# A change to a kernel

A Trainium2 kernel in raw Bass. Each change is traced through the code before it is run; then its result is given, and at the end why.

## The inputs

From the reference program:

~~~python
kernel_name = 'mk_recurrent_d1_jaxref_r4_699e76'
~~~

The reference program's inputs, by name, type and shape:

~~~text
L0_attn_x: float32 [4, 512, 512]
L0_attn_wq: float32 [2048, 512]
L0_attn_wk: float32 [512, 512]
L0_attn_wv: float32 [512, 512]
L0_attn_wo: float32 [512, 2048]
L0_ffn_gate_w: float32 [512, 1536]
L0_ffn_up_w: float32 [512, 1536]
L0_ffn_down_w: float32 [1536, 512]
L0_ffn_gate_scale: float32 [1536]
L0_ffn_up_scale: float32 [1536]
L0_ffn_down_scale: float32 [512]
~~~

## The kernel

This version passes the check below. Parts that the changes do not touch are left out, as marked.

~~~python
from contextlib import ExitStack
import concourse.bass as bass
from concourse import mybir
F32 = mybir.dt.float32
F32R = mybir.dt.float32r
BF16 = mybir.dt.bfloat16
I32 = mybir.dt.int32
ALU = mybir.AluOpType
ACT = mybir.ActivationFunctionType
P = 128
NB, S, D = 4, 512, 512
H, HKV, DH = 16, 4, 128
FF = 1536
EPS = 1e-5
KT = D // P
# ... lines 16 to 18 left out
HG = H // HKV
PT = 1 + HG
ROT = DH // 2
HALF = S // 2
BLOCKS = [(2, 0, 2, 2, 2), (2, 2, 2, 2, 2), (3, 0, HG, 3, 1), (0, 0, HG, 1, 1), (1, 0, HG, 1, 1), (0, 0, HG, 0, 1)]
NBL = len(BLOCKS)
OTILES = [(slice(0, 2), slice(HALF, S)), (slice(2, 4), slice(HALF, S)),
          (slice(0, HG), slice(P, 2 * P)), (slice(0, HG), slice(0, P))]
ODONE = [2, 2, 4, 5]
OF_BLOCK = [0, 1, None, 2, 2, 3]
NOT = len(OTILES)
LAG = 3
VD = HALF // P
QD = HG // 2
SC = QD
NEL = SC + NBL
SRING = 5
# ... lines 36 to 42 left out
LGROUPS = [(0, 2), (2, 4), (4, 8), (8, 12), (12, 16)]
# ... lines 44 to 53 left out
TRING = 3
QK = 1 + HG
# ... lines 56 to 81 left out
def attention_mlp_kernel(nc, x_nat, x_t, attn_w, wv_tab, out_w, mlp_w, scales, rope_tab, decay_tab, q_decay_tab,
                         k_decay_tab, ident_in, out):
    ctx = ExitStack()
    with ctx:
        sem = lambda name: ctx.enter_context(nc.semaphore(name))
# ... lines 87 to 95 left out
        k_decay = sb("k_decay", [P, NG, VD, HG])
# ... lines 97 to 99 left out
        xn0 = sb("xn0", [P, 2, KT, S], F32R)
# ... lines 101 to 113 left out
        aw = sb("aw", [P, 2, PT, KT, P], F32R)
# ... lines 115 to 142 left out
        q_r = sb("q_r", [P, 2, HG, S], F32R)
        k_r = sb("k_r", [P, 2, S], F32R)
        kn_r = sb("kn_r", [P, 2, NQ, Q4, VD], F32R)
        kt_sb = sb("kt_sb", [P, NQ, 2, Q4, VD])
        v_r = sb("v_r", [P, 2, TT, DH], F32R)
        vd_r = sb("vd_r", [P, VD, 2, S], F32R)
        d_sb = sb("d_sb", [P, SRING, S])
        d_r = sb("d_r", [P, SRING, 2, S], F32R)
        decay = sb("decay", [P, HG, 2, P])
        q_decay = sb("q_decay", [P, HG, HALF])
        assert nc.sbuf_base <= gu_end
        st_r = sb("st_r", [P, 2, HG, DH], F32R)
        ow = sb("ow", [P, 2, HG, D], F32R)
        o_r = sb("o_r", [P, 2, HG, S], F32R)
        acc = sb("acc", [P, NB, KT, S])
        fin = stage_all[:].rearrange("p (u t) s -> p u t s", t=2)
        bank = [ctx.enter_context(nc.psum_tensor(f"bank{i}", [P, 512], F32)) for i in range(8)]
        down_ps = bank[0:4]
        gu_ps = bank[4:7]
        sc_ps = bank[0:3]
        o_ps = [bank[3], bank[6], bank[7], bank[3]]
        inter_ps = o_ps[0:2]
        proj_ps = [bank[4], bank[5], bank[0], bank[1], bank[2]]
        out_ps = [bank[4], bank[6], bank[5], bank[4]]
        def st_bank(n):
            return bank[7] if is_first(n) else bank[3]
        def o_bank(i, last):
            return bank[4] if last and i == NOT - 1 else o_ps[i]
        tail_ps = [bank[5], bank[0], bank[3], bank[1], bank[2], bank[6]]
        SHORT = 4
        ON_DVE = (3, 5)
        TAIL = [(0, slice(HALF, S)), (1, slice(HALF, S)), (2, slice(0, S)), (3, slice(0, S)), (0, slice(0, HALF)), (1, slice(0, HALF))]
        def tail_in(u):
            return tail_sb[:, :, u, :]
        def proj_bank(n, tile):
            return ([bank[4], bank[5], bank[6], bank[4], bank[5]] if is_first(n) else proj_ps)[tile]
# ... lines 179 to 184 left out
        def xn_of(s):
            return xn12[:, s - 1] if s in (1, 2) else xn0[:]
# ... lines 187 to 204 left out
        aw_hi = sem("aw_hi"); aw_lo = sem("aw_lo"); ow_hi = sem("ow_hi"); ow_lo = sem("ow_lo")
        proj_d = sem("proj_d"); turned = sem("turned"); rot_d = sem("rot_d"); qk_sum = sem("qk_sum")
        qk_hi = sem("qk_hi"); qk_lo = sem("qk_lo")
# ... lines 208 to 214 left out
        score_d = sem("score_d"); decayed = sem("decayed"); q_decayed = sem("q_decayed")
        d_hi = sem("d_hi"); d_lo = sem("d_lo"); d_used = sem("d_used"); st_hi = sem("st_hi"); st_lo = sem("st_lo")
        o_hi = sem("o_hi"); o_lo = sem("o_lo"); out_d = sem("out_d"); acc_d = sem("acc_d")
        fin_p = sem("fin_p"); fin_d = sem("fin_d")
        last_lo = sem("last_lo"); pre_p = sem("pre_p"); pre_d = sem("pre_d")
        tail_out = sem("tail_out"); tail_acc = sem("tail_acc"); tail_p = sem("tail_p"); tail_d = sem("tail_d")
# ... lines 221 to 223 left out
        def ready(m, down=False):
# ... lines 225 to 227 left out
        def slot(e):
            return (e + VD) % SRING
        def prior(n, e):
            return n * NEL + (e - SRING + 1 if e >= SRING else e + SRING - NEL + 1 if e < NEL - SRING else e - NEL + 1)
# ... lines 232 to 242 left out
        def _(sp):
            def load_x(i):
                if i >= 3 * TT:
                    sp.wait_ge(stats_d, i - 1)
                elif i >= XRING:
                    sp.wait_ge(ln_t, i - XRING + 1)
                sp.dma_start(stage[:, NAT[i], :], x_nat[ORDER[i // TT], :, i % TT, :]).then_inc(x_in[NAT[i]], 16)
            def load_xt(s, k):
                if s == 2 and k < 2:
                    sp.wait_ge(ln_t, 2 * TT)
                elif s == 2:
                    sp.wait_ge(stats_d, 2 * TT + k - 1)
                elif k < 2:
# ... lines 256 to 258 left out
                sp.dma_start(stage[:, TURNED[s][k], :], x_t[k, :, bass.ts(ORDER[s], S)]).then_inc(xt_in[k], 16)
# ... lines 260 to 272 left out
            def load_w(m):
                if m >= WRING:
                    sp.wait_ge(w_ready, ready(m - WRING, down=True))
# ... lines 276 to 279 left out
            def spill_last(i):
                a, k = i // 2, i % 2 * 2
                sp.wait_ge(ln_lo, NB * TT)
                sp.dma_start(xn_dram[ORDER[NB - 1], :, a, k:k + 2, :], xn0[:, a, k:k + 2, :].bitcast(F32)).then_inc(xn_out, 16)
            def store_gates(s):
                for d in range(KT):
                    sp.wait_ge(gate_d, s * KT + d + 1)
                    sp.dma_start(g_dram[d, :, bass.ts(ORDER[s], S)], gout[:, d, :]).then_inc(gate_out, 16)
# ... lines 288 to 290 left out
            def load_aw(g):
                sp.dma_start(stage[:, 0:PT, :], attn_w[g]).then_inc(aw_in, 16)
# ... lines 293 to 358 left out
            for s in (2, 3):
                store_gates(s - 2)
                for m in range(MT):
# ... lines 362 to 369 left out
                    if (s, m) == AW_AT:
                        sp.wait_ge(ln_lo, NB * TT)
                        sp.dma_start(stage[:, 0:PT, :], attn_w[0]).then_inc(aw_in, 16)
# ... lines 373 to 375 left out
            sp.wait_ge(aw_lo, PT)
            sp.dma_start(stage[:, 0:HG, :], out_w[0]).then_inc(ow_in, 16)
# ... lines 378 to 384 left out
            def load_v(b, g):
                sp.dma_start(v_r[:].bitcast(F32), v_dram[b, g]).then_inc(v_in, 16)
# ... lines 387 to 399 left out
            def load_xn(n, b):
                sp.wait_ge(proj_d, n * PT + PT)
                sp.dma_start(xn0[:].bitcast(F32), xn_dram[b]).then_inc(xn_in, 16)
            def load_fin(b, u):
                if b >= 1:
                    sp.wait_ge(stored[u], 16 * b)
                sp.dma_start(fin[:, u, 0, :], x_t[u, :, bass.ts(b, S)]).then_inc(fin_ld[u], 16)
                sp.dma_start(fin[:, u, 1, :], g_dram[u, :, bass.ts(b, S)]).then_inc(fin_ld[u], 16)
            def store_fin(b, u):
                sp.wait_ge(fin_d, b * KT + u + 1)
                sp.dma_start(out[u, :, bass.ts(b, S)], fin[:, u, 0, :]).then_inc(stored[u], 16)
            def group(g, final):
                for b in range(NB):
# ... lines 413 to 421 left out
                    if final and b == 0:
                        sp.wait_ge(ow_lo, g * HG + HG)
                        for u in range(2):
                            load_fin(b, u)
                    if b == 0 and not final:
                        sp.wait_ge(ow_lo, g * HG + HG)
                        load_aw(g + 1)
                    if b == NB - 1 and not final:
                        sp.wait_ge(aw_lo, g * PT + 2 * PT)
                        sp.dma_start(stage[:, 0:HG, :], out_w[g + 1]).then_inc(ow_in, 16)
                    if not (final and b == NB - 1):
                        move_k(n + 1)
                        sp.wait_ge(d_used, n * NEL + NEL)
# ... lines 435 to 438 left out
                    elif final and b < NB - 1:
# ... lines 440 to 456 left out
            def load_tail(u):
                tokens = slice((NB - 1) * S, NB * S)
                if u == 0:
                    sp.wait_ge(proj_d, NG * NB * PT)
                sp.dma_start(tail_in(u)[:, 0, :], x_t[u, :, tokens]).then_inc(tail_ld[u], 16)
                sp.dma_start(tail_in(u)[:, 1, :], g_dram[u, :, tokens]).then_inc(tail_ld[u], 16)
            def last_stores():
                for k, (u, cols) in enumerate(TAIL):
# ... lines 465 to 467 left out
                    sp.dma_start(out[u, :, (NB - 1) * S + cols.start:(NB - 1) * S + cols.stop],
                                 tail_in(u)[:, 0, cols]).then_inc(tail_stored, 16)
# ... lines 470 to 480 left out
        def _(act):
            def norm_hi(i):
                s, j = divmod(i, TT)
                act.wait_ge(ln_t, i + 1)
                act.copy(xn_of(s)[:, 0, :, bass.ts(j, P)],
# ... lines 486 to 502 left out
            def silu_gate(s, m):
# ... lines 504 to 507 left out
                elif s >= 2:
# ... lines 509 to 529 left out
            def aw_split_hi(g, t):
                act.wait_ge(aw_in, g * 16 + 16)
                act.copy(aw[:, 0, t, :, :], stage[:, t, :]).then_inc(aw_hi, 1)
# ... lines 533 to 535 left out
            def v_round(v):
# ... lines 537 to 540 left out
                if v == 2 * TT:
                    act.wait_ge(w_ready, ready(MT - 1, down=True))
                elif v in (2 * TT + 2, 2 * TT + 3):
                    act.wait_ge(raw_d, v - 2 * TT - 1)
                elif v >= 3 * TT:
# ... lines 546 to 594 left out
            for s in (2, 3):
                for m in range(MT):
# ... lines 597 to 607 left out
                    if s == 3 and AW_FROM <= m < AW_FROM + PT:
# ... lines 609 to 614 left out
            def ow_split_hi(g, h):
# ... lines 616 to 618 left out
                act.copy(ow[:, 0, h, :], stage[:, h, :]).then_inc(ow_hi, 1)
            def qk_round(n, r):
                first = is_first(n)
                act.wait_ge(qk_sum, n * QK + r + 1)
                if not first:
                    act.wait_ge(score_d, n * NBL)
                dst = k_r[:, 0, :] if r == 0 else q_r[:, 0, r - 1, :]
                act.copy(dst, rot1[:, r % RRING, :]).then_inc(qk_hi, 1)
            def turn(n, r):
                first = is_first(n)
                ps = proj_bank(n, r)
                act.wait_ge(proj_d, n * PT + r + 1)
                if r >= RRING:
                    act.wait_ge(qk_sum, n * QK + r - RRING + 1)
                elif r == 0 and not first:
                    act.wait_ge(qk_sum, n * QK)
                act.copy(rot2[0:ROT, r % RRING, :], ps[ROT:, :])
                act.copy(rot2[ROT:, r % RRING, :], ps[0:ROT, :]).then_inc(turned, 1)
            def st_round(n):
                act.wait_ge(state_d, n + 1)
                act.copy(st_r[:, 0, :, :], st_bank(n)[:].rearrange("p (h e) -> p h e", h=HG)).then_inc(st_hi, 1)
            def decayed_round(n, e):
                if e < SC:
                    act.wait_ge(q_decayed, n * HG + 2 * e + 2)
                else:
                    act.wait_ge(decayed, n * NBL + e - SC + 1)
                if e >= SRING:
                    act.wait_ge(d_used, prior(n, e))
                else:
                    if_later(n, lambda: act.wait_ge(d_used, prior(n, e)))
                act.copy(d_r[:, slot(e), 0, :], d_sb[:, slot(e), :]).then_inc(d_hi, 1)
            def projections(n, beside={}):
                for other in beside.get(0, ()):
                    other()
                for r in range(1, QK):
# ... lines 654 to 659 left out
                for other in beside.get(QK, ()):
                    other()
                decayed_round(n, 0)
                qk_round(n, QK - 1)
# ... lines 664 to 670 left out
            def o_round(n, i, last=False):
                act.wait_ge(d_used, n * NEL + SC + ODONE[i] + 1)
# ... lines 673 to 675 left out
                act.copy(o_r[:, 0, hs, qs], o_bank(i, last)[:].rearrange("p (h c) -> p h c", h=hs.stop - hs.start)).then_inc(o_hi, 1)
            def step(n, g, b, start=False, edge=False, final=False, last=False):
# ... lines 678 to 687 left out
                for i in range(2, NOT):
# ... lines 689 to 694 left out
                if edge:
                    beside = {r: [lambda t=t: aw_split_hi(g + 1, t) for t in ts] for r, ts in ((0, (3, 4)),)}
# ... lines 697 to 706 left out
            projections(0, {1: [lambda: fuse_hi(first + 3)], -1: [lambda: fuse_hi(first + 4)],
# ... lines 708 to 710 left out
                            QK: [lambda: fuse_hi(first + 10), lambda: fuse_hi(first + 11)],
# ... lines 712 to 717 left out
        def _(dve):
# ... lines 719 to 721 left out
            def mean_var(grp):
                i0, i1 = LGROUPS[grp]
                dve.wait_ge(stats_d, i1)
                for i in range(i0, i1):
                    dve.bn_aggr(mv[:, i, :], stats[:, i, :]).then_inc(aggr_d, 1)
                dve.wait_ge(aggr_d, i1)
                dve.tensor_scalar(rs[:, 0, i0:i1], mv[:, i0:i1, 1], EPS, None, ALU.add).then_inc(var_d, 1)
            def inv_std(grp):
                i0, i1 = LGROUPS[grp]
                c = 2 * grp + max(0, grp - 3)
                guess = rs[:, 1, i0:i1]
                dve.wait_ge(pow_d, grp + 1)
                dve.tensor_tensor(rs[:, 2, i0:i1], guess, rs[:, 0, i0:i1], ALU.mult).then_inc(newton, 1)
                dve.wait_ge(newton, c + 1)
                dve.scalar_tensor_tensor(out=rs[:, 3, i0:i1], in0=rs[:, 2, i0:i1], scalar=-0.5, in1=guess,
                                         op0=ALU.mult, op1=ALU.mult).then_inc(newton, 1)
                dve.wait_ge(newton, c + 2)
                done = rstd_d if i1 <= 2 * TT else newton
                dve.scalar_tensor_tensor(out=rstd[:, i0:i1], in0=rs[:, 3, i0:i1], scalar=1.5, in1=guess,
                                         op0=ALU.add, op1=ALU.mult).then_inc(done, 1)
# ... lines 742 to 744 left out
                if i0 >= 3 * TT:
                    dve.wait_ge(row_t, 1)
                dve.tensor_copy(row_in_sb[:, 0:TT], mv[:, i0:i1, 0]).then_inc(row_src, 1)
                dve.tensor_copy(row_in_sb[:, TT:2 * TT], rstd[:, i0:i1]).then_inc(row_src, 1)
# ... lines 749 to 752 left out
            def norm_lo(i):
                s, j = divmod(i, TT)
                dve.wait_ge(ln_hi, i + 1)
                hi, lo = (xn_of(s)[:, part, :, bass.ts(j, P)] for part in range(2))
# ... lines 757 to 770 left out
            def w_exponent(q):
# ... lines 772 to 776 left out
                if m >= SLABS:
                    dve.wait_ge(w_ready, ready(m - 1, down=True))
                elif m == 1:
                    dve.wait_ge(w_ready, ready(0, down=True) if c0 >= GU else c0 // (KT * P) + 1)
# ... lines 781 to 815 left out
            def vd_mult(x, half):
# ... lines 817 to 824 left out
                for g in (2 * half, 2 * half + 1):
# ... lines 826 to 828 left out
                    dve.tensor_tensor(vd_sb[:, g % 2, :].rearrange("p (h e) -> p h e", h=HG),
                                      v_raw[:, x % 2, g, :].unsqueeze(1).broadcast_to([P, HG, DH]),
                                      k_decay[:, g, j, :].unsqueeze(2).broadcast_to([P, HG, DH]), ALU.mult).then_inc(vd_m, 1)
# ... lines 832 to 837 left out
            def aw_split_lo(g, t):
                dve.wait_ge(aw_hi, g * PT + t + 1)
                dve.tensor_tensor(aw[:, 1, t, :, :],
                                  stage[:, t, :].rearrange("p (k c) -> p k c", k=KT),
                                  aw[:, 0, t, :, :].bitcast(F32), ALU.subtract).then_inc(aw_lo, 1)
# ... lines 843 to 922 left out
            for s in (2, 3):
                for m in range(MT):
# ... lines 925 to 934 left out
                    if s == 3 and AW_FROM <= m < AW_FROM + PT:
                        aw_split_lo(0, m - AW_FROM)
            def ow_split_lo(g, h):
                dve.wait_ge(ow_hi, g * HG + h + 1)
                dve.tensor_tensor(ow[:, 1, h, :], stage[:, h, :], ow[:, 0, h, :].bitcast(F32),
                                  ALU.subtract).then_inc(ow_lo, 1)
            dve.wait_ge(rope_in, 16)
            def rotate(n, r):
                first = is_first(n)
                dve.wait_ge(turned, n * QK + r + 1)
                if r >= RRING:
                    dve.wait_ge(qk_lo, n * QK + r - RRING + 1)
                    if r > RRING:
                        dve.wait_ge(q_decayed, n * HG + r - RRING)
                elif r == 0 and not first:
                    dve.wait_ge(qk_lo, n * QK)
                    dve.wait_ge(q_decayed, n * HG)
                dve.tensor_tensor(rot1[:, r % RRING, :], proj_bank(n, r)[:], rope[:, 0, :], ALU.mult)
                dve.tensor_tensor(rot2[:, r % RRING, :], rot2[:, r % RRING, :], rope[:, 1, :],
                                  ALU.mult).then_inc(rot_d, 1)
            def qk_rest(n, r):
                dve.wait_ge(qk_hi, n * QK + r + 1)
                dst, hi = (k_r[:, 1, :], k_r[:, 0, :]) if r == 0 else (q_r[:, 1, r - 1, :], q_r[:, 0, r - 1, :])
                dve.tensor_tensor(dst, rot1[:, r % RRING, :], hi.bitcast(F32), ALU.subtract).then_inc(qk_lo, 1)
            def q_decay_head(n, h):
# ... lines 960 to 962 left out
                dve.tensor_tensor(d_sb[:, slot(e), bass.ts(h % 2, HALF)], rot1[:, (h + 1) % RRING, HALF:S],
                                  q_decay[:, h, :], ALU.mult).then_inc(q_decayed, 1)
            def turn_k(n):
                dve.wait_ge(qk_lo, n * QK + 1)
                if_later(n, lambda: dve.wait_ge(kn_in, n * 16 * NQ))
                for a in range(2):
                    dve.transpose(kt_sb[:, :, a].rearrange("p c l j -> p j c l"),
                                  k_r[:, a, 0:HALF].bitcast(F32).rearrange("p (j c l) -> p j c l", j=VD, c=NQ)).then_inc(kt_d, 1)
            def st_rest(n):
                dve.wait_ge(st_hi, n + 1)
                dve.tensor_tensor(st_r[:, 1, :, :], st_bank(n)[:].rearrange("p (h e) -> p h e", h=HG),
                                  st_r[:, 0, :, :].bitcast(F32), ALU.subtract).then_inc(st_lo, 1)
            def projections(n, g, tables=None, beside={}, after={}):
                for other in beside.get(0, ()):
                    other()
                for r in range(1, QK):
# ... lines 979 to 984 left out
                    if r == 2 and tables is not None:
# ... lines 986 to 990 left out
                dve.wait_ge(qk_sum, n * QK + QK)
                q_decay_head(n, HG - 1)
                qk_rest(n, QK - 1)
            def decay_block(n, t):
                j, h0, nh, i0, ni = BLOCKS[t]
                e = SC + t
                dve.wait_ge(score_d, n * NBL + t + 1)
# ... lines 998 to 1001 left out
                by_head = lambda ap: ap.rearrange("p (h i c) -> p h i c", h=nh, i=ni)
                dve.tensor_tensor(by_head(d_sb[:, slot(e), :]), by_head(sc_ps[t % TRING][:]),
                                  decay[:, h0:h0 + nh, i0 - j:i0 - j + ni, :], ALU.mult).then_inc(decayed, 1)
            def o_rest(n, i, last=False):
                dve.wait_ge(o_hi, n * NOT + i + 1)
                hs, qs = OTILES[i]
                dve.tensor_tensor(o_r[:, 1, hs, qs], o_bank(i, last)[:].rearrange("p (h c) -> p h c", h=hs.stop - hs.start),
                                  o_r[:, 0, hs, qs].bitcast(F32), ALU.subtract).then_inc(o_lo, 1)
            def accumulate(n, g, b, u):
                dve.wait_ge(out_d, n * KT + KT + u + 1)
                if is_first(g):
# ... lines 1013 to 1021 left out
            def last_rest(n, e):
                dve.wait_ge(d_hi, n * NEL + e + 1)
                dve.tensor_tensor(d_r[:, slot(e), 1, :], d_sb[:, slot(e), :],
                                  d_r[:, slot(e), 0, :].bitcast(F32), ALU.subtract).then_inc(last_lo, 1)
            def short_piece(k):
                u, cols = TAIL[k]
                width = cols.stop - cols.start
                x, gate = tail_in(u)[:, 0, cols], tail_in(u)[:, 1, cols]
                dve.wait_ge(tail_out, k + 1)
                dve.wait_ge(pre_d, k - SHORT + 1)
                dve.tensor_tensor(gate, tail_ps[k][:, 0:width], gate, ALU.mult).then_inc(tail_p, 1)
                dve.wait_ge(tail_p, k + 1)
                dve.tensor_tensor(x, gate, x, ALU.add).then_inc(tail_d, 1)
            def tail_piece(k):
                u, cols = TAIL[k]
                b, width = NB - 1, cols.stop - cols.start
                x, gate = tail_in(u)[:, 0, cols], tail_in(u)[:, 1, cols]
                dve.wait_ge(tail_out, k + 1)
                dve.tensor_tensor(acc[:, b, u, cols], tail_ps[k][:, 0:width], acc[:, b, u, cols],
# ... lines 1041 to 1043 left out
                dve.tensor_tensor(gate, acc[:, b, u, cols], gate, ALU.mult).then_inc(tail_p, 1)
                dve.wait_ge(tail_p, k + 1)
                dve.tensor_tensor(x, gate, x, ALU.add).then_inc(tail_d, 1)
            def step(n, g, b, start=False, edge=False, final=False, last=False):
# ... lines 1048 to 1064 left out
                for i in range(2, NOT):
# ... lines 1066 to 1078 left out
                if edge:
                    beside = {r: [lambda t=t: aw_split_lo(g + 1, t) for t in ts] for r, ts in ((0, (3, 4)),)}
# ... lines 1081 to 1100 left out
        def _(pool):
# ... lines 1102 to 1104 left out
            def power(grp):
                i0, i1 = LGROUPS[grp]
                pool.wait_ge(var_d, grp + 1)
                pool.tensor_tensor(rs[:, 1, i0:i1], rs[:, 0, i0:i1], minus_half[:, 0:i1 - i0], ALU.pow).then_inc(pow_d, 1)
# ... lines 1109 to 1125 left out
            def decayed_rest(n, e):
                pool.wait_ge(d_hi, n * NEL + e + 1)
                pool.tensor_tensor(d_r[:, slot(e), 1, :], d_sb[:, slot(e), :],
                                   d_r[:, slot(e), 0, :].bitcast(F32), ALU.subtract).then_inc(d_lo, 1)
            def projections(n, beside={}):
                for r in range(QK):
                    for other in beside.get(r, ()):
                        other()
                    pool.wait_ge(rot_d, n * QK + r + 1)
                    pool.tensor_tensor(rot1[:, r % RRING, :], rot1[:, r % RRING, :], rot2[:, r % RRING, :],
                                       ALU.add).then_inc(qk_sum, 1)
                for other in beside.get(QK, ()):
# ... lines 1138 to 1146 left out
            def ahead(k):
                u, cols = TAIL[k]
                x, gate = tail_in(u)[:, 0, cols], tail_in(u)[:, 1, cols]
                pool.wait_ge(tail_ld[u], 32)
                pool.tensor_tensor(acc[:, NB - 1, u, cols], acc[:, NB - 1, u, cols], gate, ALU.mult).then_inc(pre_p, 1)
                pool.wait_ge(pre_p, k - SHORT + 1)
                pool.tensor_tensor(x, acc[:, NB - 1, u, cols], x, ALU.add).then_inc(pre_d, 1)
# ... lines 1154 to 1168 left out
            projections(0, {1: [lambda: fuse_rest(first + 2), lambda: fuse_rest(first + 3)],
# ... lines 1170 to 1172 left out
                            QK: [lambda: fuse_rest(first + 11)]})
# ... lines 1174 to 1177 left out
        def _(pe):
            def products(dst, pairs, start=True, stop=True):
                for x, (a, b) in enumerate(pairs):
                    last = pe.matmul(dst, a, b, start=start and x == 0, stop=stop and x == len(pairs) - 1)
                return last
            SPLIT = [(0, 0), (0, 1), (1, 0)]
            def v_part(v, parts, end=len(SPLIT) - 1):
                s, j = divmod(v, TT)
                for x in parts:
                    a, c = SPLIT[x]
                    last = products(v_bank(v)[:], [(xn_of(s)[:, a, k, bass.ts(j, P)], wv[:, c, k, :]) for k in range(KT)],
                                    start=x == 0, stop=x == end)
                return last
            def v_first_high(v):
                pe.wait_ge(ln_hi, v + 1)
                for k in range(KT):
                    if v == 0:
                        pe.wait_ge(wv_hi, k + 1)
                    pe.matmul(v_bank(v)[:], xn_of(0)[:, 0, k, bass.ts(v, P)], wv[:, 0, k, :], start=k == 0, stop=False)
# ... lines 1197 to 1207 left out
            def v_tile(v):
                if v < 2 * TT:
                    pe.wait_ge(ln_lo, v + 1)
                elif v in (2 * TT, 3 * TT):
# ... lines 1212 to 1216 left out
                v_part(v, range(len(SPLIT))).then_inc(v_d, 1)
            def ln_transpose(i):
# ... lines 1219 to 1221 left out
                for k in range(KT):
                    last = pe.transpose(ln_ps(i)[:, bass.ts(k, P)], stage[:, i % XRING, bass.ts(k, P)], ident[:])
                last.then_inc(ln_t, 1)
            def turn_rows(s):
                pe.wait_ge(row_src, 2 * (s - 1))
                if s == 2:
                    pe.wait_ge(v_lo, TT)
                else:
                    pe.wait_ge(row_d, 1)
                pe.transpose(bank[7][0:2 * TT, 0:P], row_in_sb[:], ident[:]).then_inc(row_t, 1)
            def free_bank(q):
                if q >= 3:
                    pe.wait_ge(f_d if (q - 3) % 2 else silu_d, (q - 3) // 2 + 1)
                else:
                    pe.wait_ge(v_lo, q + 1)
            def gate_up_half(u, side, part):
                s, m = UNITS[u]
                return products(gu_ps[(2 * u + side) % 3][:], [(gu_w[:, m, side, k, :], xn_of(s)[:, part, k, :]) for k in range(KT)],
                                start=(part == 0), stop=(part == 1))
            def gate_up(u):
                s, m = UNITS[u]
                for side in range(2):
                    if s == 0:
                        pe.wait_ge(w_ready, 2 * m + side + 1 if m < SLABS else ready(m))
                    elif m == 0:
                        pe.wait_ge(ln_lo, TT * (s + 1))
                    free_bank(2 * u + side)
                    for part in range(2):
                        last = gate_up_half(u, side, part)
                    last.then_inc(gu_done, 1)
            def down(e):
                s, m = divmod(e, MT)
                pe.wait_ge(f_lo, e + 1)
                if s == 0:
                    pe.wait_ge(w_ready, ready(m, down=True))
                if e == 0:
                    pe.wait_ge(v_lo, 2 * TT)
                elif m == 0:
                    pe.wait_ge(gate_d, s * KT)
                for d in range(KT):
                    last = products(down_ps[d][:], [(dn_w[:, m, d, :], fsplit[:, e % FRING, part, :]) for part in range(2)],
                                    start=(m == 0), stop=(m == MT - 1))
                last.then_inc(down_d, 1)
            pe.wait_ge(warm_d, 1)
            warm_up(WARM)
            pe.wait_ge(ident_sem, 16)
            ln_transpose(0)
            ln_transpose(1)
            warm_up(WARM_MORE)
            v_first_high(0)
            v_first_high(1)
            ln_transpose(2)
            ln_transpose(3)
            v_first_low(0)
            v_first_low(1)
            v_first_high(2)
            v_first_high(3)
            v_first_low(2)
            v_first_low(3)
            for v in range(TT):
                v_first_rest(v)
            for i in range(TT, 2 * TT):
                ln_transpose(i)
            for v in range(TT, 2 * TT):
                v_tile(v)
            gate_up(UNIT[0, 0])
            gate_up(UNIT[1, 0])
            for m in range(1, MT):
                gate_up(UNIT[0, m])
                gate_up(UNIT[1, m])
                if m in (5, 9):
                    turn_rows(2 + (m - 5) // 4)
                if m >= FLAG:
                    down(m - FLAG)
            for m in range(MT - FLAG, MT):
                down(m)
            for s in (2, 3):
                for m in range(MT):
                    gate_up(UNIT[s, m])
                    if (s, m) in VT_AT:
                        v_tile(VT_AT[s, m])
                    down((s - 1) * MT + m)
# ... lines 1304 to 1310 stand in the diff
                    pe.wait_ge(f_d, NU - 1)
                elif first and tile == 1:
                    pe.wait_ge(silu_d, NU)
                elif first and tile == 2:
                    pe.wait_ge(f_d, NU)
                elif first:
                    pe.wait_ge(rot_d, tile - 2)
                elif tile == 0:
                    pe.wait_ge(rot_d, n * QK)
# ... lines 1320 to 1327 stand in the diff
                    pe.wait_ge(v_lo, NV)
                else:
                    pe.wait_ge(o_lo, n * NOT)
                pe.wait_ge(vd_in, n * 16 + 16)
                for j in range(VD):
                    last = products(st_bank(n)[:], [(kn_r[:, a, :, :, j].rearrange("p q l -> p (q l)"), vd_r[:, j, c, :]) for a, c in SPLIT],
# ... lines 1334 to 1340 stand in the diff
                    pe.wait_ge(acc_d, n * KT + 2)
                for x in range(QD):
# ... lines 1343 to 1350 stand in the diff
                    project(n, tile, g_edge)
                    for other in beside.get(tile, ()):
                        other()
            def scores(n, t):
                j, h0, nh, i0, ni = BLOCKS[t]
# ... lines 1356 to 1399 stand in the diff
                elif u == 2:
                    pe.wait_ge(rot_d, n * QK + QK + 2)
                elif u == KT - 1:
                    pe.wait_ge(acc_d, n * KT + KT + 1)
                products(out_ps[u][:], [(ow[:, a, h, bass.ts(u, P)], o_r[:, c, h, :])
                                        for h in range(HG) for a, c in SPLIT]).then_inc(out_d, 1)
            def step(n, g, b, start=False, edge=False, final=False, last=False):
                g_edge = g + 1 if edge else None
                if last:
                    for t in range(HEAD, NBL):
                        scores(n, t)
                    for t in range(NBL):
                        times_v(n, t, last=True)
                    last_out_projection(n)
                    return
                for t in range(HEAD, NBL + LAG):
                    if t < NBL:
                        scores(n, t)
                    if t == NBL:
                        project(n + 1, 0, g_edge)
                    if t >= LAG:
                        times_v(n, t - LAG)
                def first_out():
                    pe.wait_ge(o_lo, n * NOT + NOT)
                    if start:
                        pe.wait_ge(ow_lo, g * HG + HG)
                    out_projection(n, g, 0)
                projections(n + 1, g_edge, beside={2: [first_out], 3: [lambda: out_projection(n, g, 1)],
                                                   4: [lambda: scores(n + 1, 0), lambda: out_projection(n, g, 2)]})
                state(n + 1)
                out_projection(n, g, KT - 1)
                for t in range(1, HEAD):
                    scores(n + 1, t)
                inter(n + 1)
            first = (NB - 1) * MT
            project(0, 0, 0)
            down(first)
            project(0, 1, 0)
            down(first + 1)
            down(first + 2)
            project(0, 2, 0)
            down(first + 3)
            down(first + 4)
            project(0, 3, 0)
            down(first + 5)
            down(first + 6)
            project(0, 4, 0)
            for m in range(7, MT):
                down(first + m)
            state(0)
            for t in range(HEAD):
                scores(0, t)
            inter(0)
            run_steps(pe, step)
def is_first(n):
    return isinstance(n, int) and n == 0
def if_later(n, wait):
    if not is_first(n):
        wait()
def _constants():
    import numpy as np
    f = np.float32
    inv = f(1.0) / np.power(f(10000.0), np.arange(0, DH, 2, dtype=f) / f(DH)).astype(f)
    angle = (np.arange(S, dtype=f)[:, None] * inv[None, :]).astype(f).T.astype(np.float64)
    cos, sin = np.cos(angle), np.sin(angle)
    rope = np.stack([np.concatenate([cos, cos]), np.concatenate([-sin, sin])], axis=1).astype(f)
    lam = np.exp2(-8.0 * np.arange(1, H + 1, dtype=np.float64) / H)
    j = np.arange(P)[:, None, None]
    dist = P * np.arange(2)[None, :, None] + np.arange(P)[None, None, :] - j
    table = np.where(dist >= 0, np.exp(-lam[:, None, None, None] * np.maximum(dist, 0)), 0.0)
    decay = table.reshape(NG, HG, P, 2, P).transpose(0, 2, 1, 3, 4).astype(f)
    q_decay = np.exp(-lam[:, None] * np.arange(1, HALF + 1)).reshape(NG, 1, HG, HALF)
    q_decay = np.broadcast_to(q_decay, (NG, P, HG, HALF)).astype(f)
    k_decay = np.exp(-lam[:, None] * np.arange(HALF - 1, -1, -1)).reshape(NG, HG, VD, P).transpose(3, 0, 2, 1).astype(f)
    c = np.ascontiguousarray
    return rope, c(decay), c(q_decay), c(k_decay), np.eye(P, dtype=f)
def kernel(L0_attn_x, L0_attn_wq, L0_attn_wk, L0_attn_wv, L0_attn_wo, L0_ffn_gate_w, L0_ffn_up_w, L0_ffn_down_w,
           L0_ffn_gate_scale, L0_ffn_up_scale, L0_ffn_down_scale):
    import numpy as np
    import concourse.bacc as bacc
# ... lines 1480 to 1484 left out
    wq = np.asarray(L0_attn_wq).reshape(NG, HG, DH, KT, P)
    wk = np.asarray(L0_attn_wk).reshape(NG, 1, DH, KT, P)
    wv_tab = c(np.asarray(L0_attn_wv).reshape(NG * DH, KT, P).transpose(2, 1, 0))
    attn_w = c(np.concatenate([wk, wq], axis=1).transpose(0, 4, 1, 3, 2).reshape(NG, P, PT, KT * P))
    out_w = c(np.asarray(L0_attn_wo).reshape(D, NG, HG, P).transpose(1, 3, 2, 0))
# ... lines 1490 to 1504 left out
~~~

## The check

Each version is built for the chip and then run in the instruction-level simulator with its race detector on. The run must end, and the outputs must be finite and agree with the reference within bounds. A version can fail by a data race, a semaphore race, a deadlock, NaN or inf, wrong values, a read of memory that it has not written, or a refusal by the build. The simulator fills memory that was never written with NaN and refuses most reads of bytes that still belong to an earlier tile.

## Change 1, to the kernel above

~~~diff
--- before.py
+++ after.py
@@ -1304,7 +1304,7 @@
             def project(n, tile, g_edge=None):
                 first = is_first(n)
                 if g_edge is not None:
-                    pe.wait_ge(aw_lo, g_edge * PT + tile + 1)
+                    pe.wait_ge(aw_hi, g_edge * PT + tile + 1)
                 if tile == 0 and not first:
                     pe.wait_ge(xn_in, n * 16)
                 if first and tile == 0:
@@ -1320,8 +1320,12 @@
                     pe.wait_ge(acc_d, n * KT)
                 elif tile >= 2:
                     pe.wait_ge(decayed, n * NBL)
-                products(proj_bank(n, tile)[:], [(aw[:, a, tile, k, :], xn0[:, c, k, :])
-                                            for a, c in SPLIT for k in range(KT)]).then_inc(proj_d, 1)
+                products(proj_bank(n, tile)[:], [(aw[:, 0, tile, k, :], xn0[:, c, k, :]) for c in range(2) for k in range(KT)],
+                         stop=False)
+                if g_edge is not None:
+                    pe.wait_ge(aw_lo, g_edge * PT + tile + 1)
+                products(proj_bank(n, tile)[:], [(aw[:, 1, tile, k, :], xn0[:, 0, k, :]) for k in range(KT)],
+                         start=False).then_inc(proj_d, 1)
             def state(n):
                 pe.wait_ge(kn_in, n * 16 * NQ + 16 * NQ)
                 if is_first(n):
@@ -1334,7 +1338,7 @@
                                     start=(j == 0), stop=(j == VD - 1))
                 last.then_inc(state_d, 1)
             def inter(n):
-                pe.wait_ge(st_lo, n + 1)
+                pe.wait_ge(st_hi, n + 1)
                 if is_first(n):
                     pe.wait_ge(gate_d, NB * KT)
                 else:
@@ -1343,8 +1347,13 @@
                     pe.wait_ge(d_lo, n * NEL + x + 1)
                     tile = inter_ps[x][:].rearrange("p (h c) -> p h c", h=2)
                     for h in range(2):
-                        last = products(tile[:, h, :], [(st_r[:, a, 2 * x + h, :], d_r[:, slot(x), c, bass.ts(h, HALF)])
-                                                        for a, c in SPLIT], start=(h == 0), stop=False)
+                        products(tile[:, h, :], [(st_r[:, 0, 2 * x + h, :], d_r[:, slot(x), c, bass.ts(h, HALF)]) for c in range(2)],
+                                 start=(h == 0), stop=False)
+                    if x == 0:
+                        pe.wait_ge(st_lo, n + 1)
+                    for h in range(2):
+                        last = products(tile[:, h, :], [(st_r[:, 1, 2 * x + h, :], d_r[:, slot(x), 0, bass.ts(h, HALF)])],
+                                        start=False, stop=False)
                     last.then_inc(d_used, 1)
             def projections(n, g_edge=None, skip_first=1, beside={}):
                 for tile in range(skip_first, PT):
@@ -1356,44 +1365,60 @@
                 if t >= TRING:
                     pe.wait_ge(decayed, n * NBL + t - TRING + 1)
                 else:
-                    pe.wait_ge(qk_lo, n * QK + 1 + h0 + nh)
+                    pe.wait_ge(qk_hi, n * QK + 1 + h0 + nh)
+                    pe.wait_ge(qk_lo, n * QK + h0 + nh)
                     if is_first(n):
                         pe.wait_ge(gate_d, (NB - 1) * KT + t + 1)
-                products(sc_ps[t % TRING][:], [(k_r[:, a, bass.ts(j, P)], q_r[:, c, h0:h0 + nh, i0 * P:(i0 + ni) * P])
-                                               for a, c in SPLIT]).then_inc(score_d, 1)
+                keys = [k_r[:, a, bass.ts(j, P)] for a in range(2)]
+                queries = [q_r[:, c, h0:h0 + nh, i0 * P:(i0 + ni) * P] for c in range(2)]
+                products(sc_ps[t % TRING][:], [(keys[0], queries[0]), (keys[1], queries[0])], stop=False)
+                if t < TRING:
+                    pe.wait_ge(qk_lo, n * QK + 1 + h0 + nh)
+                products(sc_ps[t % TRING][:], [(keys[0], queries[1])], start=False).then_inc(score_d, 1)
             def times_v(n, t, last=False):
                 j, h0, nh, i0, ni = BLOCKS[t]
                 e = SC + t
-                pairs = lambda cols: [(v_r[:, a, j, :], d_r[:, slot(e), c, cols]) for a, c in SPLIT]
+                upper = lambda cols: [(v_r[:, a, j, :], d_r[:, slot(e), 0, cols]) for a in range(2)]
+                lower = lambda cols: [(v_r[:, 0, j, :], d_r[:, slot(e), 1, cols])]
+                halves = [slice(x * HALF, (x + 1) * HALF) for x in range(2)]
+                tiles = [o_ps[x][:].rearrange("p (h c) -> p h c", h=2)[:, :, P:HALF] for x in range(2)]
+                x = OF_BLOCK[t]
                 if t == 0:
                     pe.wait_ge(v_in, n * 16 + 16)
                 if t == NBL - 1 and last:
                     pe.wait_ge(acc_d, n * KT + KT)
                 elif t == NBL - 1:
                     pe.wait_ge(o_lo, n * NOT + 1)
+                pe.wait_ge(d_hi, n * NEL + e + 1)
+                if x is None:
+                    for y in range(2):
+                        products(tiles[y], upper(halves[y]), start=False, stop=False)
+                else:
+                    products(o_bank(x, last)[:], upper(slice(0, S)), start=t in (3, 5), stop=False)
                 if last and t in ON_DVE:
                     pe.wait_ge(last_lo, ON_DVE.index(t) + 1)
                 elif last and t > ON_DVE[0]:
                     pe.wait_ge(d_lo, n * NEL + e)
                 else:
                     pe.wait_ge(d_lo, n * NEL + e + 1)
-                if OF_BLOCK[t] is None:
-                    for x in range(2):
-                        tile = o_ps[x][:].rearrange("p (h c) -> p h c", h=2)[:, :, P:HALF]
-                        done = products(tile, pairs(slice(x * HALF, (x + 1) * HALF)), start=False, stop=True)
+                if x is None:
+                    for y in range(2):
+                        done = products(tiles[y], lower(halves[y]), start=False, stop=True)
                     done.then_inc(d_used, 1)
                 else:
-                    x = OF_BLOCK[t]
-                    products(o_bank(x, last)[:], pairs(slice(0, S)), start=t in (3, 5), stop=t in ODONE).then_inc(d_used, 1)
+                    products(o_bank(x, last)[:], lower(slice(0, S)), start=False, stop=t in ODONE).then_inc(d_used, 1)
             def last_out_projection(n):
                 pe.wait_ge(acc_d, n * KT + KT)
                 for k, (u, cols) in enumerate(TAIL):
-                    if k == 0:
-                        pe.wait_ge(o_lo, n * NOT + 2)
-                    elif k == 2:
-                        pe.wait_ge(o_lo, n * NOT + NOT)
-                    products(tail_ps[k][:, 0:cols.stop - cols.start], [(ow[:, a, h, bass.ts(u, P)], o_r[:, c, h, cols])
-                                                                       for h in range(HG) for a, c in SPLIT]).then_inc(tail_out, 1)
+                    ready = n * NOT + (2 if k < 2 else NOT)
+                    piece = tail_ps[k][:, 0:cols.stop - cols.start]
+                    if k in (0, 2):
+                        pe.wait_ge(o_hi, ready)
+                    products(piece, [(ow[:, a, h, bass.ts(u, P)], o_r[:, 0, h, cols]) for h in range(HG) for a in range(2)], stop=False)
+                    if k in (0, 2):
+                        pe.wait_ge(o_lo, ready)
+                    products(piece, [(ow[:, 0, h, bass.ts(u, P)], o_r[:, 1, h, cols]) for h in range(HG)],
+                             start=False).then_inc(tail_out, 1)
             def out_projection(n, g, u):
                 if u == 0:
                     pe.wait_ge(rot_d, n * QK + QK + 1)
~~~

### Trace

1. Diff inventory.
- `project`: the first wait is now `aw_hi`. Eight high-weight matmuls are followed by an `aw_lo` wait, then four matmuls on `aw[:, 1]`. It touches `proj_bank` and `proj_d`.
- `inter`: the opening `st_lo` wait becomes `st_hi`. High products into `inter_ps[0]` come before `st_lo`, and low products follow.
- `scores`: `qk_hi` and a smaller `qk_lo` come first, and the full `qk_lo` comes before the last product. It touches `sc_ps`, banks 0 to 2.
- `times_v`: a `d_hi` wait and the upper products come before `d_lo` or `last_lo`. It touches banks 3, 6 and 7, and bank 4 in the last step.
- `last_out_projection`: `o_hi` comes before the products with `o_r[:, 0]`, and `o_lo` before those with `o_r[:, 1]`. It touches `tail_ps`.

2. `project`, data. `aw_split_hi` increments `aw_hi` after each tile copy, so `g_edge * PT + tile + 1` covers tile 0 at 1 and tile 4 at 5. The low half is written by `aw_split_lo`, whose `aw_lo` is awaited before `aw[:, 1, tile]` is read. The pairs are (0,0), (0,1), (1,0), the same set as `SPLIT`. The first call starts with a true start flag and the second passes `start=False`, so the group sums 12 products.

3. `project`, banks. Did `aw_lo` also free a bank? In the first pass, tile 0 waits `f_d, NU - 1`, tile 1 `silu_d, NU`, tile 2 `f_d, NU`, and tiles 3 and 4 `rot_d, tile - 2`. Later passes wait `rot_d, n * QK`, `acc_d, n * KT` or `decayed, n * NBL`. All stand before the first product, and steps without an edge never had an `aw_lo` wait, so the bank release does not rest on it.

4. `scores`, data. For t = 0, h0 + nh = 2, giving `qk_hi` 3 and `qk_lo` 2. Row 0 is the key, so both key halves and query heads 0 and 1 high are written. The low part of head 1 needs `qk_lo` 3, which is awaited before `(keys[0], queries[1])`. For t = 1 and 2 the sum is 4, giving `qk_hi` 5, `qk_lo` 4 and then 5. For t = 3 to 5 these were met earlier on the same queue.

5. `scores`, banks. For n >= 1, `proj_ps[2:5]` are banks 0, 1 and 2, the same as `sc_ps`. Can an early score overwrite a projection that is still being read? At t = 0, `qk_hi` 3 means `qk_round` row 2 finished, which waited `qk_sum` 3. Pool gave that after `rot_d` 3, and the DVE rotation had waited `turned` 3. Both readers of bank 0 are finished. t = 1 and 2 need `qk_hi` 5, covering rows 3 and 4. For n = 0 the `gate_d` waits release the down banks. For t >= 3 `decayed` frees the bank.

6. `times_v`. `d_hi, n * NEL + e + 1` covers the high copy of exactly entry e. Upper gives (v0,d0), (v1,d0) and lower gives (v0,d1), complete. In the last step at t = 4, `d_lo` is awaited at n * NEL + e, because entry t = 3 went to `last_lo`: the count closes. Starts are at t = 3 (bank 7) and t = 5 (bank 3, or bank 4 when last), once each, with the lower call at `start=False`. The t = 5 release (`o_lo, n * NOT + 1` or `acc_d`) precedes the products. Bank 7 at t = 3 was last read by o tile 2 of the previous step, and `first_out` waited `o_lo` for all of that. For n = 0 it held the state, and `st_lo` has been awaited by the end of `inter(0)`.

7. `last_out_projection`. At k = 0, `o_hi` n * NOT + 2 covers both right-half tiles, and bank 5 is released by `acc_d`. The `o_lo` wait inside k = 0 precedes k = 1 and k = 2, so the reads of bank 3 (o tile 0) and bank 6 (o tile 1) are over before they are reused. Banks 0 to 2 were read by decay blocks whose `d_hi` has been met. At k = 2, `o_hi` and then `o_lo` reach n * NOT + 4. The local `ready` hides the outer function only inside this function, where it is not called.

8. `inter`, data. `st_hi, n + 1` covers `st_r[:, 0]`, and `d_lo` covers both halves of `d_r` slot x. `st_r[:, 1]` is read only after `st_lo`. The start flag is raised once per bank, at h = 0, so the low pass accumulates correctly.

9. `inter`, banks. What else did `st_lo` protect? `inter_ps = o_ps[0:2]` gives banks 3 and 6. `st_bank(n)` is bank 7 for n = 0 and bank 3 for every later n.
At n = 0, state is in bank 7 while x = 0 writes bank 3, so there is no overlap.
At n = 1, `state(1)` accumulates into bank 3. ACT's `st_round` copies bank 3 and raises `st_hi` to 2. DVE's `st_rest` waits `st_hi` 2 and only then reads `st_bank(1)[:]`, bank 3 again, raising `st_lo` to 2. PE now waits `st_hi` 2 as well and, with h = 0, x = 0, issues a start matmul into the same bank 3. One increment releases both the DVE read and the PE overwrite. The `st_lo` wait comes after four matmuls into that bank.

10. Can another wait close it? `d_lo, n * NEL + 1` depends on the first decayed entry, made from `q_decayed` 2 and `d_hi`, not from `st_rest`. `acc_d, n * KT + 2` asks for two accumulations of the previous step, whose products PE issues beside tiles 2 and 3, before `state`. `scores(n + 1, t)` waits on `qk_lo` up to the last query row, which has no printed dependence on `st_rest`. DVE's placement of `st_rest` among accumulations and rotations is in lines left out. Only if it stood before the second accumulation or the last `qk_rest` would one of those waits cover it. No printed line orders it so.

11. Consequence. The Trainium skill's PSUM page says a TensorE write and a VectorE read on one bank and quadrant at once raise a collision; it asks for semaphores by bank. The overwrite could also corrupt `st_r[:, 1]`, but the unordered access itself is met first. The middle and last steps repeat it.

12. Deadlock. Each added high-part wait is a predecessor of the low-part wait already required, and no increment moved behind a new dependency. No cycle appears.

13. Weighing. Four of the five moved waits keep their buffer and bank release. In `inter`, bank 3 is both the state's source and the first output bank from n = 1 on, and the printed waits leave DVE's read unordered with PE's start matmul. The forecast is a data race on bank 3, with the hidden DVE order of `st_rest` as the remaining doubt.

Verdict before the run: it fails with a data race (chance of passing: 22 in 100).

### Result

The version failed with a data race.

~~~text
PsumBankConflict: PSUM bank conflict (core 0): PE WRITE(bank3) and the earlier DVE READ(bank3) both use PSUM bank 3, partitions 0-31, and nothing orders them: the earlier instruction is DVE instruction #360 and engine PE is only synchronized with DVE instructions through #359.
Prior Instruction I-3003 : DVE TensorTensor wait:S[st_hi]>=2 out=[dt.float32r@st_r_set+512:[[1024, 128], [1, 512]]] in=[dt.float32@bank3_set:[[512, 128], [1, 512]], dt.float32@st_r_set:[[1024, 128], [1, 512]]] op=AluOpType.subtract  update:S[st_lo]++1
Current Instruction I-6751 :  PE Matmult wait:S[d_lo]>=9 out=[dt.float32@bank3_set:[[512, 128], [1, 256]]] in=[dt.float32r@d_r_set+2048:[[5120, 128], [1, 256]], dt.float32r@st_r_set:[[1024, 128], [1, 128]]] start_tensor_calc=True stop_tensor_calc=False tile_size=(128, 128) tile_position=(0, 0) 
~~~

## Trying a fix

Steps 9 and 10 found it. The message's `st_hi` >= 2 on DVE #360 is `st_rest(1)`; the matmul's `d_lo` >= 9 is `n * NEL + x + 1` with `NEL` 8, n = 1, x = 0. A repair can put `st_lo` before that first bank 3 write for later n.

~~~diff
--- before.py
+++ after.py
@@ -1340,4 +1340,5 @@
             def inter(n):
                 pe.wait_ge(st_hi, n + 1)
+                if_later(n, lambda: pe.wait_ge(st_lo, n + 1))
                 if is_first(n):
                     pe.wait_ge(gate_d, NB * KT)
~~~

For n >= 1 PE now waits until `st_rest` has finished reading bank 3 before `inter` starts there. The n = 0 state is in bank 7, so its early high products may stay. The added wait restores an order that the kernel already had and adds no increment, so a new deadlock is unlikely. For n >= 1 the later `st_lo` wait is merely met already. The main risk is a second conflict in one of the other four moved waits, which the trace found covered. Chance of passing: 90 in 100.

The patched version passed the check.

The run confirms that, with the added wait, the checker accepts the whole version; it was not run on a chip. The patch cures the fault: for n >= 1 `st_lo` again orders `st_rest`'s read before PE's write. It gives up the early high products in `inter` for those steps, keeping them at n = 0. Issuing the x = 1 high products, which go to bank 6, before `st_lo` could have kept some; no run tested that.

## Why change 1 failed

A TensorE write and a VectorE read on one bank and quadrant must be ordered; the message and the PSUM page of the Trainium skill give this rule. The passing kernel opened `inter` with `pe.wait_ge(st_lo, n + 1)`, which guarded the bank as well as the low half. On a chip the result could be a collision error, or a low half computed from overwritten state. No chip run is shown here.

The trace in hindsight. The trace's forecast was right, and step 9 decided it, naming bank 3, n = 1 and the shared `st_hi` 2. Step 10 left open where `st_rest` stands in DVE's order, which is in left-out lines. The message settles that doubt: `acc_d`, `qk_lo` and `d_lo` left PE synchronized only through #359, one short of the read. The pass of the patched version, which keeps the four other splits, agrees with steps 2 to 7 for the checker.

To carry over. When a wait is moved behind some of the instructions that it preceded, check whether it also guarded memory that they overwrite, such as a PSUM bank that another engine still reads, and check it for the later steps, where the bank map may differ from the first.
